# Moving the attention head's input work and its query, key and value preparation to the end of the last peeled step before the loop

A Trainium2 kernel in raw Bass, reviewed for correctness before it was run.

## The reference

~~~python
import numpy as np
import jax
import jax.numpy as jnp
def _softmax(x, axis=-1):
    return jax.nn.softmax(x, axis=axis)
def _gelu(x):
    return jax.nn.gelu(x, approximate=True)
def _silu(x):
    return jax.nn.silu(x)
def _sigmoid(x):
    return jax.nn.sigmoid(x)
def _layernorm(x, axis=-1, eps=1e-05):
    m = jnp.mean(x, axis=axis, keepdims=True)
    v = jnp.var(x, axis=axis, keepdims=True)
    return (x - m) / jnp.sqrt(v + eps)
def _scatter_add(tgt, idx, src, axis=0):
    return tgt.at[idx].add(src)
def _segment_sum(src, seg, n):
    return jax.ops.segment_sum(src, seg, n)
kernel_name = 'mk_adaln_d1_jaxref_r2_01b6d6'
def setup_inputs(seed: int=0):
    np.random.seed(seed)
    _w = jnp.asarray
    def _L0_attn_setup():
        import jax, jax.numpy as jnp
        import numpy as np
        DIMS, HEAD = (512, 16)
        HD = DIMS // HEAD
        MAX_ITER = 3
        B, T = (4, 1024)
        def _ln(x, w, eps=1e-05):
            m = jnp.mean(x, axis=-1, keepdims=True)
            v = jnp.var(x, axis=-1, keepdims=True)
            return (x - m) * jax.lax.rsqrt(v + eps) * w
        key = jax.random.key(seed)
        ks = jax.random.split(key, 10)
        n = lambda k, s: jax.random.normal(k, s, jnp.float32) * 0.02
        z = lambda s: jnp.zeros(s, jnp.float32)
        o = lambda s: jnp.ones(s, jnp.float32)
        return {'x': jax.random.normal(ks[0], (B, T, DIMS), jnp.float32), 'Wq': n(ks[1], (DIMS, DIMS)), 'bq': z((DIMS,)), 'Wk': n(ks[2], (DIMS, DIMS)), 'Wv': n(ks[3], (DIMS, DIMS)), 'bv': z((DIMS,)), 'Wo': n(ks[4], (DIMS, DIMS)), 'bo': z((DIMS,)), 'lna_w': o((DIMS,)), 'lnc_w': o((HD,)), 'lnd_w': o((HD,)), 'Wlq': n(ks[5], (HD, HD)), 'blq': z((HD,)), 'Wlk': n(ks[6], (HD, HD)), 'blk': z((HD,)), 'Wlv': n(ks[7], (HD, HD)), 'blv': z((HD,)), 'temp': jnp.float32(1.0), 'threshold': jnp.float32(0.01), 'factor': jnp.float32(0.1)}
    _L0_attn_in = _L0_attn_setup()
    def _L0_ffn_setup():
        import jax, jax.numpy as jnp
        import numpy as np
        BLOCK_SIZE = 32
        FP6_E2M3_MAX = 7.5
        def _build_fp6_e2m3_grid():
            vals = set()
            for bits in range(64):
                s = bits >> 5 & 1
                e = bits >> 3 & 3
                m = bits & 7
                v = m / 8.0 if e == 0 else (1.0 + m / 8.0) * 2.0 ** (e - 1)
                vals.add(-v if s else v)
            return np.array(sorted(vals), dtype=np.float32)
        _GRID = jnp.asarray(_build_fp6_e2m3_grid())
        def _nearest_on_grid(x, grid):
            idx = jnp.clip(jnp.searchsorted(grid, x), 0, grid.shape[0] - 1)
            idx_lo = jnp.maximum(idx - 1, 0)
            v_hi = grid[idx]
            v_lo = grid[idx_lo]
            return jnp.where(jnp.abs(x - v_lo) <= jnp.abs(x - v_hi), v_lo, v_hi)
        def _mx_quantize(t, eps=1e-30):
            rows, K = t.shape
            blocks = t.reshape(rows, K // BLOCK_SIZE, BLOCK_SIZE)
            scales = jnp.maximum(jnp.max(jnp.abs(blocks), axis=-1) / FP6_E2M3_MAX, eps)
            q = _nearest_on_grid(blocks / scales[..., None], _GRID)
            return (q, scales)
        key = jax.random.key(seed)
        k1, k2, k3 = jax.random.split(key, 3)
        x = jax.random.normal(k1, (8, 4096, 512), dtype=jnp.float32)
        weight = jax.random.normal(k2, (512, 512), dtype=jnp.float32) * 0.02
        bias = jax.random.normal(k3, (512,), dtype=jnp.float32) * 0.02
        return {'x': x, 'weight': weight, 'bias': bias}
    _L0_ffn_in = _L0_ffn_setup()
    _L0_c = _w((lambda *s: np.random.randn(*s).astype(np.float32) * 0.05)(8, 512))
    _L0_wmod = _w((lambda *s: np.random.randn(*s).astype(np.float32) * 0.05)(512, 6 * 512) * 512 ** (-0.5))
    _d = {'L0_attn_x': _L0_attn_in['x'], 'L0_attn_Wq': _L0_attn_in['Wq'], 'L0_attn_bq': _L0_attn_in['bq'], 'L0_attn_Wk': _L0_attn_in['Wk'], 'L0_attn_Wv': _L0_attn_in['Wv'], 'L0_attn_bv': _L0_attn_in['bv'], 'L0_attn_Wo': _L0_attn_in['Wo'], 'L0_attn_bo': _L0_attn_in['bo'], 'L0_attn_lna_w': _L0_attn_in['lna_w'], 'L0_attn_lnc_w': _L0_attn_in['lnc_w'], 'L0_attn_lnd_w': _L0_attn_in['lnd_w'], 'L0_attn_Wlq': _L0_attn_in['Wlq'], 'L0_attn_blq': _L0_attn_in['blq'], 'L0_attn_Wlk': _L0_attn_in['Wlk'], 'L0_attn_blk': _L0_attn_in['blk'], 'L0_attn_Wlv': _L0_attn_in['Wlv'], 'L0_attn_blv': _L0_attn_in['blv'], 'L0_attn_temp': _L0_attn_in['temp'], 'L0_attn_threshold': _L0_attn_in['threshold'], 'L0_attn_factor': _L0_attn_in['factor'], 'L0_ffn_weight': _L0_ffn_in['weight'], 'L0_ffn_bias': _L0_ffn_in['bias'], 'L0_c': _L0_c, 'L0_wmod': _L0_wmod}
    _x0 = _d['L0_attn_x']
    _d['L0_attn_x'] = jax.random.normal(jax.random.fold_in(jax.random.key(seed), 1), (8, 1024, 512), dtype=_x0.dtype)
    del _x0
    return _d
def reference(L0_attn_x, L0_attn_Wq, L0_attn_bq, L0_attn_Wk, L0_attn_Wv, L0_attn_bv, L0_attn_Wo, L0_attn_bo, L0_attn_lna_w, L0_attn_lnc_w, L0_attn_lnd_w, L0_attn_Wlq, L0_attn_blq, L0_attn_Wlk, L0_attn_blk, L0_attn_Wlv, L0_attn_blv, L0_attn_temp, L0_attn_threshold, L0_attn_factor, L0_ffn_weight, L0_ffn_bias, L0_c, L0_wmod):
    def _L0_attn_ref(x, Wq, bq, Wk, Wv, bv, Wo, bo, lna_w, lnc_w, lnd_w, Wlq, blq, Wlk, blk, Wlv, blv, temp, threshold, factor):
        import jax, jax.numpy as jnp
        import numpy as np
        DIMS, HEAD = (512, 16)
        HD = DIMS // HEAD
        MAX_ITER = 3
        B, T = (4, 1024)
        def _ln(x, w, eps=1e-05):
            m = jnp.mean(x, axis=-1, keepdims=True)
            v = jnp.var(x, axis=-1, keepdims=True)
            return (x - m) * jax.lax.rsqrt(v + eps) * w
        Bn, Tn, D = x.shape
        H, hd = (HEAD, HD)
        temp0 = jax.lax.stop_gradient(temp)
        thr = jax.lax.stop_gradient(threshold)
        fac = jax.lax.stop_gradient(factor)
        scale = hd ** (-0.25)
        xn = _ln(x, lna_w)
        q = (xn @ Wq.T + bq) * scale
        k = xn @ Wk.T * scale
        v = xn @ Wv.T + bv
        shp = lambda t: t.reshape(Bn, Tn, H, hd).transpose(0, 2, 1, 3)
        q, k, v = (shp(q), shp(k), shp(v))
        E = H
        sm_scale = 1.0 / float(np.sqrt(hd))
        qcur, kcur, vcur = (q, k, v)
        prev = jnp.zeros_like(q)
        attn_out = jnp.zeros_like(q)
        done = jnp.asarray(False)
        for it in range(MAX_ITER):
            ql = qcur[:, :, :E] @ Wlq.T + blq
            kl = kcur[:, :, :E] @ Wlk.T + blk
            vl = vcur[:, :, :E] @ Wlv.T + blv
            t_it = temp0 + 0.005 * it
            tscale = jnp.where((t_it != 1.0) & (t_it > 0), jax.lax.rsqrt(t_it), 1.0)
            qs = _ln(ql, lnc_w) * tscale
            ks_ = _ln(kl, lnd_w)
            logits = jnp.einsum('bhqd,bhkd->bhqk', qs, ks_) * sm_scale
            ai = jnp.einsum('bhqk,bhkd->bhqd', jax.nn.softmax(logits, axis=-1), vl)
            iter_out = jnp.zeros_like(qcur).at[:, :, :E].set(ai)
            diff = jnp.mean(jnp.abs(iter_out - prev))
            attn_out = jnp.where(done, attn_out, iter_out)
            done = done | (diff < thr + fac * diff) & (it > 0)
            prev = iter_out
            qcur = qcur + iter_out
            kcur, vcur = (kl, vl)
        out = attn_out.transpose(0, 2, 1, 3).reshape(Bn, Tn, D)
        return out @ Wo.T + bo
    def _L0_ffn_ref(x, weight, bias):
        import jax, jax.numpy as jnp
        import numpy as np
        BLOCK_SIZE = 32
        FP6_E2M3_MAX = 7.5
        def _build_fp6_e2m3_grid():
            vals = set()
            for bits in range(64):
                s = bits >> 5 & 1
                e = bits >> 3 & 3
                m = bits & 7
                v = m / 8.0 if e == 0 else (1.0 + m / 8.0) * 2.0 ** (e - 1)
                vals.add(-v if s else v)
            return np.array(sorted(vals), dtype=np.float32)
        _GRID = jnp.asarray(_build_fp6_e2m3_grid())
        def _nearest_on_grid(x, grid):
            idx = jnp.clip(jnp.searchsorted(grid, x), 0, grid.shape[0] - 1)
            idx_lo = jnp.maximum(idx - 1, 0)
            v_hi = grid[idx]
            v_lo = grid[idx_lo]
            return jnp.where(jnp.abs(x - v_lo) <= jnp.abs(x - v_hi), v_lo, v_hi)
        def _mx_quantize(t, eps=1e-30):
            rows, K = t.shape
            blocks = t.reshape(rows, K // BLOCK_SIZE, BLOCK_SIZE)
            scales = jnp.maximum(jnp.max(jnp.abs(blocks), axis=-1) / FP6_E2M3_MAX, eps)
            q = _nearest_on_grid(blocks / scales[..., None], _GRID)
            return (q, scales)
        batch_shape = x.shape[:-1]
        in_features = x.shape[-1]
        x2 = x.astype(jnp.float32).reshape(-1, in_features)
        w2 = weight.astype(jnp.float32)
        xq, xs = _mx_quantize(x2)
        wq, ws = _mx_quantize(w2)
        xd = (xq * xs[..., None]).reshape(x2.shape)
        wd = (wq * ws[..., None]).reshape(w2.shape)
        out = xd @ wd.T + bias
        return out.reshape(*batch_shape, -1)
    x = L0_attn_x
    mod = (_silu(L0_c) @ L0_wmod).reshape(L0_c.shape[0], 6, 1, -1)
    sa, ca, ga, sb, cb, gb = (mod[:, 0], mod[:, 1], mod[:, 2], mod[:, 3], mod[:, 4], mod[:, 5])
    ga = (2 * (ga >= 0) - 1) * jnp.maximum(jnp.abs(ga), 0.25)
    gb = (2 * (gb >= 0) - 1) * jnp.maximum(jnp.abs(gb), 0.25)
    h = _layernorm(x, axis=-1) * (1 + ca) + sa
    x = x + ga * _L0_attn_ref(h, L0_attn_Wq, L0_attn_bq, L0_attn_Wk, L0_attn_Wv, L0_attn_bv, L0_attn_Wo, L0_attn_bo, L0_attn_lna_w, L0_attn_lnc_w, L0_attn_lnd_w, L0_attn_Wlq, L0_attn_blq, L0_attn_Wlk, L0_attn_blk, L0_attn_Wlv, L0_attn_blv, L0_attn_temp, L0_attn_threshold, L0_attn_factor)
    h = _layernorm(x, axis=-1) * (1 + cb) + sb
    x = x + gb * _L0_ffn_ref(h, L0_ffn_weight, L0_ffn_bias)
    return x
_drawn_inputs = setup_inputs
def setup_inputs(seed=0):
    import zlib
    import numpy as np
    out = dict(_drawn_inputs(seed))
    spreads = {'L0_attn_bq': (0.0, 2.0),
     'L0_attn_bv': (0.0, 0.8),
     'L0_attn_bo': (0.0, 0.328),
     'L0_attn_lna_w': (1.0, 0.6),
     'L0_attn_lnc_w': (1.0, 0.6),
     'L0_attn_lnd_w': (1.0, 0.6),
     'L0_attn_blq': (0.0, 0.8),
     'L0_attn_blk': (0.0, 0.8),
     'L0_attn_blv': (0.0, 0.8)}
    factors = {'L0_attn_Wq': 8.0,
     'L0_attn_Wk': 8.0,
     'L0_attn_Wv': 8.0,
     'L0_attn_Wo': 8.0,
     'L0_attn_Wlq': 8.0,
     'L0_attn_Wlk': 8.0,
     'L0_attn_Wlv': 8.0,
     'L0_ffn_bias': 8.0}
    for name, (base, spread) in spreads.items():
        noise = np.random.default_rng([zlib.crc32(name.encode()), seed]).standard_normal(out[name].shape)
        drawn = base * np.exp(spread * noise) if base else spread * noise
        out[name] = jnp.asarray(drawn.astype(out[name].dtype))
    for name, factor in factors.items():
        out[name] = (out[name] * factor).astype(out[name].dtype)
    return out
~~~

## The kernel before

This version passed the check below.

Parts that the change does not touch are left out, as marked.

~~~python
from contextlib import ExitStack
import concourse.bass as bass
from concourse import mybir
F32 = mybir.dt.float32
F32R = mybir.dt.float32r
BF16 = mybir.dt.bfloat16
FP8 = mybir.dt.float8e4
ALU = mybir.AluOpType
ACT = mybir.ActivationFunctionType
AX = mybir.AxisListType.X
B, T, D = 8, 1024, 512
HEADS, HD, E, ITERS = 16, 32, 16, 3
P = 128
NC = D // P
TILES = 4
GROUPS = B * T // (P * TILES)
QB = 32
NB = D // QB
EPS = 1e-5
HALF = 2
BEFORE = ((), (0,), (1,), (2, 3))
AFTER = {0: (0,), 1: (1,), 7: (2, 3), 8: (4,), 9: (5,)}
V, C, SB, GB, GBIAS, CA, SA, GA = range(8)
def build(nc, x, xh, WqT, WkT, WvT, WoT, bo, lna, BDs, rows, columns, masks, w, bias, cT, wmod, ident, out):
    mod_dram = nc.dram_tensor("mod_scratch", (B, 8, D), F32, kind="Internal").ap()
    gbT_dram = nc.dram_tensor("gbT_scratch", (B, P, 8), F32, kind="Internal").ap()
    xg = x.rearrange("b (g p j) d -> (b g) p j d", p=P, j=TILES)
    og = out.rearrange("b (g p j) d -> (b g) p j d", p=P, j=TILES)
    with ExitStack() as ctx:
        def sb(name, shape, dt=F32):
            return ctx.enter_context(nc.sbuf_tensor(name, shape, dt))
        def sem(name):
            return ctx.enter_context(nc.semaphore(name))
        XIN = sb("XIN", [P, TILES, D])
        X1 = sb("X1", [P, 4, TILES, D])
        U = sb("U", [P, 2, TILES, D])
        OUT = sb("OUT", [P, 2, TILES, D])
        Q8 = sb("Q8", [P, 2, HALF, D], FP8)
        XH = sb("XH", [P, 2, NC, D], F32R)
        XL = sb("XL", [P, 2, NC, D], F32R)
        WH = sb("WH", [P, NC, D], F32R)
        WL = sb("WL", [P, NC, D], F32R)
        YT = sb("YT", [P, NC, D])
        v_bc = sb("v_bc", [P, 2, D])
        c_bc = sb("c_bc", [P, 2, D])
        sb_bc = sb("sb_bc", [P, 2, D])
        gbT = sb("gbT", [P, 2, 8])
        bn = sb("bn", [P, 6])
        total = sb("total", [P, TILES])
        negm = sb("negm", [P, 2, TILES])
        ss = sb("ss", [P, TILES])
        sd = sb("sd", [P, 2, TILES])
        eps = sb("eps", [P, 1])
        unused = sb("unused", [P, TILES, D], BF16)
        rstd = sb("rstd", [P, 2, TILES])
        nmr = sb("nmr", [P, 2, TILES])
        amax = sb("amax", [P, 2, HALF * NB])
        s64 = sb("s64", [P, 2, HALF * NB])
        inv = sb("inv", [P, 2, HALF * NB])
        idf = sb("idf", [P, P])
        Wb = sb("Wb", [P, NC, D])
        msp = sb("msp", [P, 5, D])
        row_bc = sb("row_bc", [P, D])
        xs = sb("xs", [P, D])
        hs = sb("hs", [P, D])
        SH = sb("SH", [P, NC, P], F32R)
        SL = sb("SL", [P, NC, P], F32R)
        mv = sb("mv", [P, 2])
        col = sb("col", [P, 24])
        LNC, LND, BLK, BLV, BQ, BV, TEMP, THR, FAC, GM = 0, 1, 2, 3, 4, 8, 12, 13, 14, 16
        aux = sb("aux", [P, 8])
        BD = sb("BD", [P, 4, P])
        bdm = sb("bdm", [P, 2])
        ones = sb("ones", [P, P])
        lrow = sb("lrow", [1, 3, P])
        lsm = sb("lsm", [1, 2])
        mk = sb("mk", [2, P + D])
        early, late = (sb(n, [P, 4, D]) for n in ("early", "late"))
        qT, kT, vT, qc = (early[:, n, :].rearrange("p (c r) -> p c r", c=NC) for n in range(4))
        knT, hT = (late[:, n, :].rearrange("p (c r) -> p c r", c=NC) for n in range(2))
        vn, cur = (late[:, n, :] for n in range(2, 4))
        sq = sb("sq", [P, 2, D])
        kn = sq[:, 0, :]
        ex = sq[:, 0, :].rearrange("p (q c t) -> p q c t", q=4, c=NC)
        lg = sq[:, 1, :].rearrange("p (q c t) -> p q c t", q=4, c=NC)
        eT = sq[:, 1, :].rearrange("p (q c t) -> p q c t", q=4, c=NC)
        st = sb("st", [P, 8, 32])
        prev, att = (sb(n, [P, D]) for n in ("prev", "att"))
        tsc = sb("tsc", [P, 6, ITERS])
        dn = sb("dn", [P, 8])
        mod_w = {2: OUT[:, 0, :, :], 4: OUT[:, 1, :, :], 3: U[:, 0, :, :],
                 5: X1[:, 2, :, :], 1: U[:, 1, :, :], 0: Wb[:]}
        MODS = list(mod_w)
        Wf = X1[:, 3, :, :]
        Wk = OUT[:, 1, :, :]
        mods = {n: YT[0:B, n, :] for n in range(4)} | {4: msp[0:B, 0, :], 5: msp[0:B, 1, :]}
        mrow = [a[0:B, n, :] for a in (early, late) for n in range(4)]
        borow, birow, tmp8 = msp[0:B, 2, :], msp[0:B, 3, :], hs[0:B, :]
        cTs = sb("cTs", [P, NC, B])
        cE = sb("cE", [P, NC, B])
        gbTs = sq[:, 0, 0:8 * B].rearrange("p (b n) -> p b n", n=8)
        ps = ctx.enter_context(nc.psum_tensor("ps", [P, 8, D], F32))
        XT_BANK, OT_BANK, YN_BANK = 0, 2, 4
        ba, bb = ps[:, 6, :], ps[:, 7, :]
        x_loaded, x_loaded_1 = sem("x_loaded"), sem("x_loaded_1")
        v_in = [sem(f"v_in{i}") for i in range(2)]
        c_in = [sem(f"c_in{i}") for i in range(2)]
        sb_in = [sem(f"sb_in{i}") for i in range(2)]
        gb_in = [sem(f"gb_in{i}") for i in range(2)]
        stored = [sem(f"stored{i}") for i in range(2)]
        (x1_done, sum_done, mean_done, ss_done, sd_done, rs_done, nm_done, z_done, u_done, h_done, am_done,
# ... lines 112 to 124 left out
        (exp_c, silu_done, mod_mm, mod_cp, rows_done, rows2_done, gb_mm, gb_cp, wd_done, wt_mm, wt_high,
         wt_low, var_done, std_done, hs_done, hT_mm, hT_cp, q_mm, k_mm, v_mm, q_ready, kT_ready, vT_ready,
         rows_ok, blq_mm, par_done, t_ok, t_sqrt, qc_mm, kc_mm, vn_mm, kv_mm, qc_cp, kc_sq, vn_cp, vq_mm,
         lvar_done, lstd_done, kn_done, knT_mm, knT_cp, lg_mm, sub_done, ex_done, eT_done, pv_mm,
         ai_done, aiT_mm, dsum_done, dsum_mm, stop_done, attT_mm, attT_cp, proj_mm, sxd_done, sxT_mm,
         sxh_cp, sxl_done, sy_mm, head_out) = (sem(n) for n in (
             "exp_c", "silu_done", "mod_mm", "mod_cp", "rows_done", "rows2_done", "gb_mm", "gb_cp",
             "wd_done", "wt_mm", "wt_high", "wt_low", "var_done", "std_done", "hs_done", "hT_mm", "hT_cp",
             "q_mm", "k_mm", "v_mm", "q_ready", "kT_ready", "vT_ready", "rows_ok", "blq_mm", "par_done",
             "t_ok", "t_sqrt", "qc_mm", "kc_mm", "vn_mm", "kv_mm", "qc_cp", "kc_sq", "vn_cp", "vq_mm",
             "lvar_done", "lstd_done", "kn_done", "knT_mm", "knT_cp", "lg_mm", "sub_done", "ex_done",
             "eT_done", "pv_mm", "ai_done", "aiT_mm", "dsum_done", "dsum_mm", "stop_done", "attT_mm",
# ... lines 137 to 142 left out
        class Step:
            def __init__(self, i, off, peeled):
                self.i, self.off, self.peeled = i, off, peeled
            def has(self, k):
                return not self.peeled or 0 <= self.off + k < GROUPS
            def group(self, k=0):
                return 4 * self.i + (self.off + k)
# ... lines 150 to 159 left out
            def place(self, o):
                return 4 * (self.off - 1) + o if not self.peeled else None
            def stores(self, k):
                return 32 * self.i + 16 * ((self.off + k) // 2)
# ... lines 164 to 176 left out
        def _(sp):
# ... lines 178 to 234 left out
            def step(s):
                if s.off == GROUPS - 3:
# ... lines 237 to 239 left out
                    for b in range(B):
                        sp.dma_start(msp[E * b:E * b + E, 0:1, :], mod_dram[b:b + 1, GA:GA + 1, :].to_broadcast([E, 1, D])
                                     ).then_inc(msp2_in, 16)
                        sp.dma_start(msp[E * b:E * b + E, 1:5, :], mod_dram[b:b + 1, 1:5, :].to_broadcast([E, 4, D])
                                     ).then_inc(msp2_in, 16)
                if s.has(3) and not (s.peeled and s.off < -1):
                    sp.wait_ge(x1_done, s.count(2, 1 if s.peeled and s.off == -1 else 2, 2))
                    sp.dma_start(XIN[:], xg[bass.ds(s.group(3), 1)].rearrange("a p j d -> (a p) j d")
                                 ).then_inc(x_loaded, 16)
                if s.off % 2 == 1 and s.off >= 1:
                    if s.has(3):
                        bp = s.parity(3)
# ... lines 252 to 260 left out
                if s.has(-1):
                    sp.wait_ge(o_done, s.count(4, -1, 4))
                    sp.dma_start(og[bass.ds(s.group(-1), 1)].rearrange("a p j d -> (a p) j d"),
                                 OUT[:, s.slot(-1, 2), :, :]).then_inc(stored[s.slot(-1, 2)], 16)
                if s.peeled and s.off == -3:
                    vector_loads()
                if s.peeled and s.off == -1:
                    late_vectors()
                if s.peeled and s.off == 0:
                    sp.wait_ge(q_mm, 1)
                    sp.dma_start(Wb[:], chunked(WvT)).then_inc(wv_in, 16)
# ... lines 272 to 281 left out
        def _(pool):
# ... lines 283 to 285 left out
            nc.gpsimd.memset(att[:], 0.0).then_inc(zeroed, 1)
            nc.gpsimd.memset(tsc[:, 5, 1:ITERS], 1.0).then_inc(zeroed, 1)
            nc.gpsimd.memset(tsc[:, 5, 0:1], 0.0).then_inc(zeroed, 1)
            def spread(a):
                return a.unsqueeze(1).to_broadcast([P, HALF, D])
# ... lines 291 to 304 left out
            def add_attn_bias(s, k):
                bp = s.parity(k)
                pool.wait_ge(v_in[bp], s.arrived(k))
                if s.peeled and s.off + k == 1:
                    pool.wait_ge(x_loaded_1, 16)
                else:
                    pool.wait_ge(x_loaded, 16 if s.peeled and s.off + k == 0 else s.count(16, k, 0))
                if not s.peeled or s.off + k >= 4:
                    pool.wait_ge(o_done, s.count(4, k - 4, 4))
                if s.peeled and s.off + k == 2:
                    pool.wait_ge(mod_mm, 4)
                x_in = X1[:, 1, :, :] if s.peeled and s.off + k == 1 else XIN
                for h in range(2):
                    j = slice(HALF * h, HALF * (h + 1))
# ... lines 319 to 328 left out
        def _(act):
            A = nc.scalar
# ... lines 331 to 337 left out
            def chunked(bank):
                return bank.rearrange("p (c r) -> p c r", c=NC)
            def norm_std(n):
                act.wait_ge(var_done, n + 1)
                A.activation(st[:, 1, n:n + 1], st[:, 0, n:n + 1], ACT.Sqrt).then_inc(std_done, 1)
            def high_parts(s, k, c):
                if c == 0 and (not s.peeled or s.off + k >= 2):
                    act.wait_ge(ot_done, s.count(4, k - 2, 4))
                act.wait_ge(xt_done, s.count(4, k, c + 1))
                A.activation(XH[:, s.slot(k, 2), c, :], ps[:, XT_BANK + c % 2, :],
                             ACT.Identity).then_inc(xh_done, 1)
            def normalise(s, k):
                sl = s.slot(k, 2)
                act.wait_ge(nm_done, s.count(1, k, 1))
                if not s.peeled or s.off + k >= 2:
                    act.wait_ge(xt_done, s.count(4, k - 2, 4))
                for j in range(TILES):
                    A.activation(U[:, sl, j, :], X1[:, s.slot(k, 4), j, :], ACT.Identity,
                                 bias=nmr[:, sl, j:j + 1], scale=rstd[:, sl, j:j + 1]).then_inc(z_done, 1)
            def sums(s, k, h):
                act.wait_ge(x1_done, s.count(2, k, h + 1))
                for j in range(HALF * h, HALF * (h + 1)):
                    A.activation(unused[:, j, :], X1[:, s.slot(k, 4), j, :], ACT.Identity,
                                 accum_out=total[:, j:j + 1]).then_inc(sum_done, 1)
            def deviations(s, k, h):
                sl = s.slot(k, 2)
                if h == 0:
                    act.wait_ge(sum_done, s.count(4, k, 4))
                    A.activation(negm[:, sl, :], total[:], ACT.Identity, scale=-1.0 / D).then_inc(mean_done, 1)
                    act.wait_ge(mean_done, s.count(1, k, 1))
                for j in range(HALF * h, HALF * (h + 1)):
                    A.activation(unused[:, j, :], X1[:, s.slot(k, 4), j, :], ACT.Square, bias=negm[:, sl, j:j + 1],
                                 accum_out=ss[:, j:j + 1]).then_inc(ss_done, 1)
                if h == 1:
                    act.wait_ge(ss_done, s.count(4, k, 4))
                    A.activation(sd[:, sl, :], ss[:], ACT.Sqrt, scale=1.0 / D, bias=eps[:]).then_inc(sd_done, 1)
            def scale_output(s, o):
                bp = s.parity(0)
                if o == 0:
                    act.wait_ge(gb_in[bp], s.arrived(0))
                if not s.peeled or s.off > 0:
                    act.wait_ge(yn_done, s.count(4, -1, o + 1))
                act.wait_ge(ot_done, s.count(4, 0, o + 1))
                A.activation(YT[:, o, :], ps[:, OT_BANK + o % 2, :], ACT.Identity,
                             bias=gbT[:, bp, 4 + o:5 + o], scale=gbT[:, bp, o:o + 1]).then_inc(yt_done, 1)
            def attend(s, n):
                if n == 0:
                    act.wait_ge(qc_mm, s.round())
                    A.activation(qc, chunked(ba), ACT.Identity, bias=aux[:, 0:1]).then_inc(qc_cp, 1)
                    A.activation(sq[:, 0, :], ba, ACT.Square, bias=aux[:, 0:1]).then_inc(qc_cp, 1)
                    act.wait_ge(kc_mm, s.round())
                    A.activation(sq[:, 1, :], bb, ACT.Square).then_inc(kc_sq, 1)
                elif n == 2:
                    act.wait_ge(lvar_done, s.round())
                    A.activation(st[:, 2, :], st[:, 1, :], ACT.Sqrt).then_inc(lstd_done, 1)
                elif n == 3:
                    act.wait_ge(knT_mm, s.round())
                    A.activation(knT, chunked(bb), ACT.Identity, scale=aux[:, 1:2]).then_inc(knT_cp, 1)
                    act.wait_ge(vn_mm, s.round())
                    A.copy(vn, ba).then_inc(vn_cp, 1)
                elif n == 4:
                    act.wait_ge(kv_mm, s.round(2, 1))
                    A.activation(kT, chunked(ba), ACT.Identity, bias=col[:, BLK:BLK + 1]).then_inc(kT_ready, 1)
                    act.wait_ge(kv_mm, s.round(2, 2))
                    A.activation(vT, chunked(bb), ACT.Identity, bias=col[:, BLV:BLV + 1]).then_inc(vT_ready, 1)
                elif n == 10:
                    act.wait_ge(sub_done, s.round())
                    A.activation(ex, lg, ACT.Exp).then_inc(ex_done, 1)
            def before(n):
                if n == 0:
                    act.wait_ge(hT_mm, 1)
                    A.copy(hT, chunked(ba)).then_inc(hT_cp, 1)
                elif n == 2:
                    act.wait_ge(k_mm, 1)
                    A.activation(kT, chunked(ba), ACT.Identity, scale=float(HD) ** -0.25).then_inc(kT_ready, 1)
                elif n == 3:
                    act.wait_ge(v_mm, 1)
                    for c in range(NC):
                        a = A.activation(vT[:, c, :], bb[:, c * P:(c + 1) * P], ACT.Identity,
                                         bias=col[:, BV + c:BV + c + 1])
                    a.then_inc(vT_ready, 1)
            def after(n):
                if n == 0:
                    act.wait_ge(attT_mm, 1)
                    A.copy(hT, chunked(ba)).then_inc(attT_cp, 1)
                elif n == 3:
                    norm_std(2)
                elif n == 4:
                    act.wait_ge(sxT_mm, 1)
                    A.activation(SH[:], chunked(ba), ACT.Identity).then_inc(sxh_cp, 1)
            def step(s):
                if s.has(2):
                    normalise(s, 2)
                if s.peeled and s.off == -2:
                    for k in range(NC):
                        act.wait_ge(wt_mm, k + 1)
                        A.activation(WH[:, k, :], ps[:, 2 + k, :], ACT.Identity).then_inc(wt_high, 1)
                    for i in range(3, 6):
                        copy_mod(i)
                for o in range(NC):
                    if s.has(0):
                        scale_output(s, o)
                    if s.has(1) and o in (1, 2):
                        high_parts(s, 1, 2 * o - 2)
                        high_parts(s, 1, 2 * o - 1)
                    if s.has(3) and o == 3:
                        deviations(s, 3, 1)
                    if s.has(0):
                        if not s.peeled:
                            attend(s, s.place(o))
                        elif s.off == 0:
                            for n in BEFORE[o]:
                                before(n)
                        else:
                            for n in AFTER.get(4 * (s.off - (GROUPS - 3)) + o, ()):
                                after(n)
                    if s.has(3) and o < 2:
                        sums(s, 3, o)
                    elif s.has(3) and o == 2:
                        deviations(s, 3, 0)
                if s.peeled and s.off == -1:
                    act.wait_ge(t_ok, 1)
                    A.activation(tsc[:, 4, :], tsc[:, 3, :], ACT.Sqrt).then_inc(t_sqrt, 1)
                    norm_std(0)
                    norm_std(1)
            steps(act, step)
        @block.tensor
        def _(pe):
            M, TR = nc.tensor.matmul, nc.tensor.transpose
            def modulation(i):
                pe.wait_ge(wmod_in[i], 16)
                if i >= 2:
                    pe.wait_ge(mod_cp, i - 1)
                for k in range(NC):
                    m = M(ps[0:B, i % 2, :], cE[:, k, :], mod_w[MODS[i]][:, k, :], start=k == 0, stop=k == NC - 1)
                m.then_inc(mod_mm, 1)
            def turn(dst, src, signal):
                for k in range(NC):
                    m = TR(dst[:, k * P:(k + 1) * P], src[:, k * P:(k + 1) * P], idf[:])
                m.then_inc(signal, 1)
            pe.wait_ge(silu_done, 1)
            for i in range(3):
                modulation(i)
            pe.wait_ge(small_in, 16)
            pe.wait_ge(wd_done, 2)
            for k in range(NC):
                for c in range(NC):
                    m = TR(ps[:, 2 + k, c * P:(c + 1) * P], Wf[:, c, k * P:(k + 1) * P], idf[:])
                m.then_inc(wt_mm, 1)
            for i in range(3, 6):
                modulation(i)
            pe.wait_ge(rows_done, 1)
            for n in range(8):
                m = TR(bb[:, n * B:(n + 1) * B], mrow[GB + n // 4][:, (n % 4) * P:(n % 4 + 1) * P],
                       idf[0:B, 0:B])
            m.then_inc(gb_mm, 1)
            pe.wait_ge(cleared, 1)
            pe.wait_ge(rows_ok, 2)
            M(ba[:, 0:1], lrow[0:1, 0, :], ones[0:1, 0:1], start=True, stop=True).then_inc(blq_mm, 1)
            def transposes(s, k, c):
                if not s.peeled or s.off + k > 0 or c >= 2:
                    pe.wait_ge(xh_done, s.count(4, k, c - 1))
                    pe.wait_ge(xl_done, s.count(4, k, c - 1))
                else:
                    pe.wait_ge(mod_cp, 6)
                for j in range(TILES):
                    if c == 0 and j % HALF == 0:
                        pe.wait_ge(xd_done, s.count(2, k, j // HALF + 1))
                    m = TR(ps[:, XT_BANK + c % 2, j * P:(j + 1) * P], U[:, s.slot(k, 2), j, c * P:(c + 1) * P], idf[:])
                m.then_inc(xt_done, 1)
            def product(s, o):
                bank = ps[:, OT_BANK + o % 2, :]
                oc = slice(o * P, (o + 1) * P)
                sl = s.slot(0, 2)
                if not s.peeled or s.off > 0 or o >= 2:
                    pe.wait_ge(yt_done, s.count(4, 0, o - 1))
                else:
                    pe.wait_ge(wt_low, NC)
                for k in range(NC):
                    if o == 0:
                        pe.wait_ge(xh_done, s.count(4, 0, k + 1))
                    M(bank, WH[:, k, oc], XH[:, sl, k, :], start=k == 0, stop=False)
                    M(bank, WL[:, k, oc], XH[:, sl, k, :], start=False, stop=False)
                for k in range(NC):
                    if o == 0:
                        pe.wait_ge(xl_done, s.count(4, 0, k + 1))
                    m = M(bank, WH[:, k, oc], XL[:, sl, k, :], start=False, stop=k == NC - 1)
                m.then_inc(ot_done, 1)
            def back(s, k, o):
                pe.wait_ge(yt_done, s.count(4, k, o + 1))
                if not s.peeled or s.off + k > 0 or o >= 2:
                    pe.wait_ge(o_done, s.count(4, k, o - 1))
                for j in range(TILES):
                    m = TR(ps[:, YN_BANK + o % 2, j * P:(j + 1) * P], YT[:, o, j * P:(j + 1) * P], idf[:])
                m.then_inc(yn_done, 1)
            def project(bank, state, dg, row, signal):
                for c in range(NC):
                    r = slice(c * P, (c + 1) * P)
                    M(bank[:, r], ones[0:1, :], lrow[0:1, row, :], start=True, stop=False)
                    m = M(bank[:, r], state[:, c, :], BD[:, dg, :], start=False, stop=True)
                m.then_inc(signal, 1)
            def attend(s, n):
                if n == 0:
                    pe.wait_ge(q_ready, s.round())
                    pe.wait_ge(kT_ready, s.round())
                    M(ba, BD[:, 0, :], qT, start=True, stop=True).then_inc(qc_mm, 1)
                    pe.wait_ge(stop_done, s.round())
                    pe.wait_ge(vT_ready, s.round())
                    project(bb, kT, 2, 1, kc_mm)
                elif n == 1:
                    pe.wait_ge(qc_cp, s.round(2, 2))
                    for c in range(NC):
                        m = M(ba[:, 4 * c:4 * c + 4], sq[:, 0, c * P:(c + 1) * P], col[:, GM:GM + 4],
                              start=True, stop=True)
                    m.then_inc(vq_mm, 1)
# ... lines 553 to 628 left out
            def step(s):
                for o in range(NC):
                    if not s.peeled and 6 <= s.place(o) <= 8:
                        pe.wait_ge(lg_mm, s.round(4, s.place(o) - 5))
                    if s.has(0):
                        product(s, o)
                    if s.has(0) and o > 0:
                        back(s, 0, o - 1)
                    if s.has(0):
                        if not s.peeled:
                            attend(s, s.place(o))
                        elif s.off == 0:
                            for n in BEFORE[o]:
                                before(n)
                        else:
                            for n in AFTER.get(4 * (s.off - (GROUPS - 3)) + o, ()):
                                after(n)
                    if s.has(1) and o in (1, 2):
                        transposes(s, 1, 2 * o - 2)
                        transposes(s, 1, 2 * o - 1)
# ... lines 649 to 652 left out
        def _(dve):
            W_ = nc.vector
            TT, TS, STT, RED, REC = (W_.tensor_tensor, W_.tensor_scalar, W_.scalar_tensor_tensor,
# ... lines 656 to 674 left out
            def temperatures():
                t0, ok, no, t1, rs = (tsc[:, n, :] for n in range(5))
                for it in range(ITERS):
                    link(TS(tsc[:, 0, it:it + 1], col[:, TEMP:TEMP + 1], 0.005 * it, None, ALU.add))
                link(TS(ok, t0, 0.0, None, ALU.is_gt))
                link(TS(no, t0, 1.0, None, ALU.not_equal))
                link(TT(ok, ok, no, ALU.mult))
                link(TS(no, ok, -1.0, 1.0, ALU.mult, ALU.add))
                link(TT(t0, t0, ok, ALU.mult))
                TT(t1, t0, no, ALU.add).then_inc(t_ok, 1)
                dve.wait_ge(t_sqrt, 1)
                link(REC(rs, rs))
                link(TT(rs, rs, ok, ALU.mult))
# ... lines 688 to 733 left out
            def norm(dst, src, n):
# ... lines 735 to 739 left out
                link(TS(dst, src, mv[:, 0:1], st[:, 3, n:n + 1], ALU.subtract, ALU.mult))
            def head_input():
                temperatures()
                dve.wait_ge(zeroed, 5)
# ... lines 744 to 766 left out
            def attend(s, n):
# ... lines 768 to 774 left out
                elif n == 2:
                    dve.wait_ge(lstd_done, s.round())
                    REC(st[:, 3, :], st[:, 2, :]).then_inc(lrs_done, 1)
                    dve.wait_ge(lrs_done, s.round())
                    TS(st[:, 4, 0:16], st[:, 3, 0:16], tsc[:, 4, bass.ds(s.i, 1)], None, ALU.mult)
                    TT(heads(kn), heads(bb), wide16(st[:, 3, 16:32]), ALU.mult).then_inc(kn_done, 1)
                elif n == 9:
# ... lines 782 to 816 left out
                elif n == 14:
# ... lines 818 to 825 left out
                    dve.wait_ge(dn_step, s.round(5, 3))
                    TT(dn[:, 5:6], dn[:, 4:5], tsc[:, 5, bass.ds(s.i, 1)], ALU.mult).then_inc(dn_step, 1)
                    dve.wait_ge(dn_step, s.round(5, 4))
                    TT(dn[:, 6:7], dn[:, 6:7], dn[:, 5:6], ALU.max).then_inc(dn_step, 1)
# ... lines 830 to 837 left out
                    link(TT(hs[:], hs[:], msp[:, 0, :], ALU.mult))
                    link(TT(xs[:], xs[:], hs[:], ALU.add))
                elif n == 2:
                    norm(hs[:], xs[:], 2)
                    link(TT(hs[:], hs[:], msp[:, 1, :], ALU.mult))
                    link(TT(hs[:], hs[:], msp[:, 2, :], ALU.add))
                elif n == 3:
                    quantise(hs[:].unsqueeze(1), 0, NB).then_inc(sxd_done, 1)
                    link(TT(xs[:], xs[:], msp[:, 4, :], ALU.add))
                elif n == 4:
                    dve.wait_ge(sxh_cp, 1)
                    TT(SL[:], chunked(ba), SH[:].bitcast(F32), ALU.subtract).then_inc(sxl_done, 1)
                elif n == 5:
                    dve.wait_ge(sy_mm, 1)
                    link(TT(hs[:], bb, msp[:, 3, :], ALU.mult))
                    TT(xs[:], xs[:], hs[:], ALU.add).then_inc(head_out, 1)
            def low_parts(s, k, c):
                if c == 0 and (not s.peeled or s.off + k >= 2):
                    dve.wait_ge(ot_done, s.count(4, k - 2, 4))
                dve.wait_ge(xh_done, s.count(4, k, c + 1))
                TT(XL[:, s.slot(k, 2), c, :], ps[:, XT_BANK + c % 2, :], XH[:, s.slot(k, 2), c, :].bitcast(F32),
                   ALU.subtract).then_inc(xl_done, 1)
            def scales(s, k):
                sl = s.slot(k, 2)
                dve.wait_ge(sd_done, s.count(1, k, 1))
                REC(rstd[:, sl, :], sd[:, sl, :]).then_inc(rs_done, 1)
                dve.wait_ge(rs_done, s.count(1, k, 1))
                TT(nmr[:, sl, :], negm[:, sl, :], rstd[:, sl, :], ALU.mult).then_inc(nm_done, 1)
            def quantised(s, k, part):
                u = [U[:, s.slot(k, 2), HALF * h:HALF * (h + 1), :].rearrange("p j (n k) -> p (j n) k", k=QB)
                     for h in range(2)]
                q = [Q8[:, h].rearrange("p j (n k) -> p (j n) k", k=QB) for h in range(2)]
                wide = lambda a, h: a[:, h, :].unsqueeze(2).to_broadcast([P, HALF * NB, QB])
                if part == 0:
                    for h in range(2):
                        dve.wait_ge(h_done, s.count(2, k, h + 1))
                        RED(amax[:, h, :], u[h], AX, ALU.max, apply_absolute_value=True).then_inc(am_done, 1)
                    for h in range(2):
                        dve.wait_ge(am_done, s.count(2, k, h + 1))
                        TS(s64[:, h, :], amax[:, h, :], 64.0 / 7.5, 64e-30, ALU.mult, ALU.max).then_inc(s_done, 1)
                    for h in range(2):
                        dve.wait_ge(s_done, s.count(2, k, h + 1))
                        REC(inv[:, h, :], s64[:, h, :]).then_inc(iv_done, 1)
                if part == 1:
                    for h in range(2):
                        dve.wait_ge(gb_mm, 1)
                        dve.wait_ge(iv_done, s.count(2, k, h + 1))
                        TT(q[h], u[h], wide(inv, h), ALU.mult, saturate=False).then_inc(q_done, 1)
                    for h in range(2):
                        dve.wait_ge(gb_mm, 1)
                        dve.wait_ge(q_done, s.count(2, k, h + 1))
                        TT(u[h], q[h], wide(s64, h), ALU.mult).then_inc(xd_done, 1)
            def add_chunk(s, k, o):
                c = slice(o * P, (o + 1) * P)
                if o == 0 and (not s.peeled or s.off + k >= 2):
                    dve.wait_ge(stored[s.slot(k, 2)], s.stores(k))
                dve.wait_ge(yn_done, s.count(4, k, o + 1))
                TT(OUT[:, s.slot(k, 2), :, c], ps[:, YN_BANK + o % 2, :].rearrange("p (j c) -> p j c", j=TILES),
                   X1[:, s.slot(k, 4), :, c], ALU.add).then_inc(o_done, 1)
            def slot(s, o):
                if not s.has(0):
                    return
                if not s.peeled:
                    attend(s, s.place(o))
                elif s.off == 0:
                    for n in BEFORE[o]:
                        before(n)
                else:
                    for n in AFTER.get(4 * (s.off - (GROUPS - 3)) + o, ()):
                        after(n)
            def step(s):
                if s.has(1):
                    quantised(s, 1, 0)
                if s.has(-1):
                    add_chunk(s, -1, 2)
                    add_chunk(s, -1, 3)
                if s.has(2):
                    scales(s, 2)
                if s.peeled and s.off == -2:
                    constants()
                if s.has(1):
                    quantised(s, 1, 1)
                slot(s, 0)
                for o in range(2):
                    if s.has(1):
                        low_parts(s, 1, 2 * o)
                        low_parts(s, 1, 2 * o + 1)
                    if s.has(0):
                        add_chunk(s, 0, o)
                    slot(s, o + 1)
                slot(s, 3)
                if s.peeled and s.off == -1:
                    head_input()
            steps(dve, step)
            add_chunk(Step(0, GROUPS - 1, True), 0, 2)
            add_chunk(Step(0, GROUPS - 1, True), 0, 3)
def kernel(L0_attn_x, L0_attn_Wq, L0_attn_bq, L0_attn_Wk, L0_attn_Wv, L0_attn_bv, L0_attn_Wo, L0_attn_bo,
           L0_attn_lna_w, L0_attn_lnc_w, L0_attn_lnd_w, L0_attn_Wlq, L0_attn_blq, L0_attn_Wlk, L0_attn_blk,
           L0_attn_Wlv, L0_attn_blv, L0_attn_temp, L0_attn_threshold, L0_attn_factor, L0_ffn_weight,
           L0_ffn_bias, L0_c, L0_wmod):
    import numpy as np
    import concourse.bacc as bacc
    from concourse.bass_utils import run_bass_kernel_spmd
    t = lambda a: np.ascontiguousarray(np.asarray(a).T)
    chunks = lambda a: np.asarray(a).reshape(NC, P).T
    four = lambda a: np.tile(np.asarray(a), 4)[:, None]
    down = lambda a: np.full((P, 1), np.asarray(a), np.float32)
    r = np.arange(P)
    odd = (r // E) % 2
    group_mean = (np.equal.outer(r // HD, np.arange(4)) / HD).astype(np.float32)
    parity = np.stack([odd == 0, odd == 1]).astype(np.float32)
    other = np.where(np.stack([odd == 1, odd == 0]), np.float32(-1e30), np.float32(0))
    diagonals = np.zeros((P, 4, P), np.float32)
    for i, a in enumerate((L0_attn_Wlq, L0_attn_Wlk, L0_attn_Wlk, L0_attn_Wlv)):
        for q in range(4):
            diagonals[HD * q:HD * q + HD, i, HD * q:HD * q + HD] = np.asarray(a).T
    arrays = {
        "x": np.asarray(L0_attn_x), "xh": np.ascontiguousarray(np.asarray(L0_attn_x)[:, :E]).reshape(P, D),
        "WqT": t(L0_attn_Wq), "WkT": t(L0_attn_Wk), "WvT": t(L0_attn_Wv), "WoT": t(L0_attn_Wo),
        "bo": np.asarray(L0_attn_bo), "lna": np.asarray(L0_attn_lna_w), "BDs": diagonals,
        "rows": np.stack([np.tile(np.asarray(a), 4) for a in (L0_attn_blq, L0_attn_blk, L0_attn_blv)])[None],
        "columns": np.ascontiguousarray(np.concatenate(
            [four(L0_attn_lnc_w), four(L0_attn_lnd_w), four(L0_attn_blk), four(L0_attn_blv),
             chunks(L0_attn_bq), chunks(L0_attn_bv), down(L0_attn_temp), down(L0_attn_threshold),
             down(L0_attn_factor), down(0), group_mean], axis=1)),
        "masks": np.concatenate([parity] + [other] * 4, axis=1),
        "w": np.asarray(L0_ffn_weight), "bias": np.asarray(L0_ffn_bias), "cT": t(L0_c),
        "wmod": np.asarray(L0_wmod), "ident": np.eye(P, dtype=np.float32),
    }
    nc = bacc.Bacc("TRN2", target_bir_lowering=False, num_devices=1)
    args = {n: nc.dram_tensor("in_" + n, a.shape, mybir.dt.from_np(a.dtype), kind="ExternalInput").ap()
            for n, a in arrays.items()}
    o = nc.dram_tensor("out", (B, T, D), F32, kind="ExternalOutput").ap()
    build(nc, out=o, **args)
    res = run_bass_kernel_spmd(nc, [{"in_" + n: a for n, a in arrays.items()}], core_ids=[0])
    return res.results[0]["out"]
~~~

## The change

The small attention problem for the first 16 tokens is threaded through the pipeline of the quantised linear layer. The change moves `head_input` on the vector engine, with the square roots that the scalar engine supplies for it, from the step at offset -1 to the last slot of the step at offset 0. All four `before` stages go into that slot too, by `BEFORE = ((), (), (), (0, 1, 2, 3))`. The main pipeline can then fill without waiting for the head, which still finishes before the loop's first `attend`.

~~~diff
--- before.py
+++ after.py
@@ -17,9 +17,9 @@
 QB = 32
 NB = D // QB
 EPS = 1e-5
 HALF = 2
-BEFORE = ((), (0,), (1,), (2, 3))
+BEFORE = ((), (), (), (0, 1, 2, 3))
 AFTER = {0: (0,), 1: (1,), 7: (2, 3), 8: (4,), 9: (5,)}
 V, C, SB, GB, GBIAS, CA, SA, GA = range(8)
 def build(nc, x, xh, WqT, WkT, WvT, WoT, bo, lna, BDs, rows, columns, masks, w, bias, cT, wmod, ident, out):
     mod_dram = nc.dram_tensor("mod_scratch", (B, 8, D), F32, kind="Internal").ap()
@@ -441,8 +441,13 @@
                         high_parts(s, 1, 2 * o - 2)
                         high_parts(s, 1, 2 * o - 1)
                     if s.has(3) and o == 3:
                         deviations(s, 3, 1)
+                    if s.peeled and s.off == 0 and o == 3:
+                        act.wait_ge(t_ok, 1)
+                        A.activation(tsc[:, 4, :], tsc[:, 3, :], ACT.Sqrt).then_inc(t_sqrt, 1)
+                        norm_std(0)
+                        norm_std(1)
                     if s.has(0):
                         if not s.peeled:
                             attend(s, s.place(o))
                         elif s.off == 0:
@@ -454,13 +459,8 @@
                     if s.has(3) and o < 2:
                         sums(s, 3, o)
                     elif s.has(3) and o == 2:
                         deviations(s, 3, 0)
-                if s.peeled and s.off == -1:
-                    act.wait_ge(t_ok, 1)
-                    A.activation(tsc[:, 4, :], tsc[:, 3, :], ACT.Sqrt).then_inc(t_sqrt, 1)
-                    norm_std(0)
-                    norm_std(1)
             steps(act, step)
         @block.tensor
         def _(pe):
             M, TR = nc.tensor.matmul, nc.tensor.transpose
@@ -924,11 +924,11 @@
                         low_parts(s, 1, 2 * o + 1)
                     if s.has(0):
                         add_chunk(s, 0, o)
                     slot(s, o + 1)
+                if s.peeled and s.off == 0:
+                    head_input()
                 slot(s, 3)
-                if s.peeled and s.off == -1:
-                    head_input()
             steps(dve, step)
             add_chunk(Step(0, GROUPS - 1, True), 0, 2)
             add_chunk(Step(0, GROUPS - 1, True), 0, 3)
 def kernel(L0_attn_x, L0_attn_Wq, L0_attn_bq, L0_attn_Wk, L0_attn_Wv, L0_attn_bv, L0_attn_Wo, L0_attn_bo,
~~~

## The check

The check is the build for the chip, then a run in the instruction-level simulator with its race detector on. The run must end, and the outputs must be finite and agree with the reference within bounds. The ways it can end:

A. it passes
B. a data race: two accesses to the same memory (SBUF, PSUM or DRAM) that nothing orders, a PSUM bank conflict among them
C. a semaphore race: a wait that different increments can meet, or an increment or clear that is not ordered with a wait and can change what the wait sees
D. deadlock or hang: instructions wait on each other for ever, whether the build finds the cycle, the simulator stops, or the run times out
E. NaN or inf turns up in an output or on the way
F. wrong values: finite, but they differ from the reference by more than the check allows
G. a read of memory that was never written or still holds another tile's data, or an access out of bounds
H. the build refuses the kernel: no space, an operand or instruction that the hardware rules do not allow, or a check of the builder such as low-precision accumulation
I. the chip stops the program with an error

## The review, before the run

`GROUPS` is 16, so the edit touches only peeled offsets -1 and 0. No tile, bank, operand or formula changes. The risk lies in new wait cycles and in orderings that the old position gave for free.

**Deadlock between ACT and DVE.** At offset 0, `o == 3`, ACT now runs `scale_output(s, 3)`, `deviations(s, 3, 1)`, `act.wait_ge(t_ok, 1)`, the two `norm_std` calls, then `before(0..3)`. DVE reaches `head_input()` after `low_parts(s, 1, 0..3)` and `add_chunk(s, 0, 0..1)`.
- `low_parts` needs four `xh_done` of group 1. ACT issues them at `o` 1 and 2, before the `t_ok` wait.
- `add_chunk(s, 0, 1)` needs `yn_done` 2. PE's `back(s, 0, 1)` gives it at `o == 2` once `yt_done` is 2, also ahead of the wait.
- ACT's `scale_output(s, 3)` needs `ot_done` 4. `product(s, 3)` needs only `yt_done` 2. `back(s, 0, 2)` needs `yt_done` 3 and `o_done` 1, which `add_chunk(s, 0, 0)` supplies.

No edge leads from these back to `head_input`.

**Deadlock through Pool and SP.** ACT's group-3 statistics now precede the head work, so they need `x1_done` of group 3 and hence the XIN load. SP issues that load at offset 0 before `sp.wait_ge(q_mm, 1)`. Its guard is `x1_done` of group 2, from the step before. Pool needs no `o_done` below group 4. The group-4 load waits behind `q_mm`, but nothing at offset 0 needs it.

**PE prelude.** PE waits `rows_ok` 2 before its steps. If `head_input` supplied it, the old version would have hung: at offset -1 DVE ran `low_parts` first, which needs PE's steps. So it comes from earlier code.

**The four stages back to back.** By the visible readers, hT and k pass through `ba`, and v through `bb`. ACT takes 0, 2, 3 in order, waiting `hT_mm`, `k_mm`, `v_mm`. SP refills `Wb` only after `q_mm`. All engines share the `BEFORE` table, so their stage order agrees and each increment still occurs once.

**Buffers.**
- `Wk` lies in `OUT[:, 1]`. Group 1 first writes that slot at offset 1 after `yn_done`, which PE gives after its k matmuls in program order.
- qT, kT, vT and hT overlay the modulation rows, and are now written later than before.
- `col` for ACT's v bias remains covered by the `t_ok` wait before `before(3)`.
- Banks 0 to 5 belong to the main pipeline; the head uses 6 and 7.
- `st` and `tsc` pass between ACT and DVE through `var_done`/`std_done` and `t_ok`/`t_sqrt`, unchanged.
- `tsc[:, 4]` is used in the loop after DVE has finished `head_input`.

**Least trusted place.** Previously, everything in `head_input` also preceded PE's `before(0)` indirectly. DVE's `scales(s, 2)` came later, ACT's `normalise(s, 2)` waited `nm_done`, and `back(s, 0, 0)` waited `yt_done`. That path now precedes `head_input`, so only direct semaphores such as `hs_done` remain. The critical case is the `ba[:, 0:1]` result signalled by `blq_mm`. If DVE reads it after signalling `hs_done`, and PE does not wait `par_done`, the hT transpose into `ba` would race. Those lines are not shown. The dedicated `par_done`, listed just after `blq_mm`, suggests the reuse is guarded or the read is earlier. Later consumers of aux and BD follow `q_ready`, which DVE would signal after `head_input`.

**Numerics.** The same operations run on the same operands; only their schedule differs.

Chances: A 0.74, B 0.10, C 0.02, D 0.07, E 0.01, F 0.03, G 0.01, H 0.01, I 0.01.

Forecast: A

## The result

The version passed the check.

## Which parts matter

Each of these was run through the same check:

- the change without its part at lines 21 to 21 (from `BEFORE = ((), (0,), (1,), (2, 3))`) of the kernel before: deadlocked ("DeadlockException: Deadlock detected! / simulate(): machine quiescent with 37 timeline(s) still parked — deadlock: /   core 0 I-107: parked on SemWait { wait: SyncWait { sync_type: semaphore, id: 181, ant_name: Some("q_mm"), wait_mode: sem_ge_imm, wait_value: Some(1), wait_reg: None }, receive_overhead_ns: 0 }")
- the change without its part at lines 445 to 445 (from `if s.has(0):`) of the kernel before: deadlocked ("DeadlockException: Deadlock detected! / simulate(): machine quiescent with 22 timeline(s) still parked — deadlock: /   core 0 I-107: parked on SemWait { wait: SyncWait { sync_type: semaphore, id: 181, ant_name: Some("q_mm"), wait_mode: sem_ge_imm, wait_value: Some(1), wait_reg: None }, receive_overhead_ns: 0 }")
- the change without its part at lines 458 to 462 (from `if s.peeled and s.off == -1:`) of the kernel before: deadlocked ("DeadlockException: Deadlock detected! / simulate(): machine quiescent with 30 timeline(s) still parked — deadlock: /   core 0 I-107: parked on SemWait { wait: SyncWait { sync_type: semaphore, id: 181, ant_name: Some("q_mm"), wait_mode: sem_ge_imm, wait_value: Some(1), wait_reg: None }, receive_overhead_ns: 0 }")

## Why

In the lines shown, the move does not deadlock because ACT, DVE and PE now meet the head work after the calls at offset 0 that the others need to reach it. Three runs with one part left out deadlocked, so none of these three parts can be left out alone.

**ACT against DVE, the old block.** `t_ok` is raised inside `temperatures()`, which `head_input()` calls. On DVE that call now follows `low_parts(s, 1, 0)` to `low_parts(s, 1, 3)` at offset 0. Each of those waits for `xh_done`, raised by `high_parts` on ACT at `o` 1 and 2.

With the old ACT block also kept, ACT stops at `act.wait_ge(t_ok, 1)` at the end of offset -1. Its `high_parts` for group 1 stand later, at offset 0. DVE stops in `low_parts(s, 1, 0)`, ahead of the `head_input()` that would raise `t_ok`. ACT waits for DVE and DVE for ACT, and that run deadlocked. The accepted version reaches the wait only at `o == 3`, after all four `high_parts`.

**The square roots.** Without the new ACT block nothing in the lines shown raises `t_sqrt`, so `dve.wait_ge(t_sqrt, 1)` inside `temperatures()` never ends. That run deadlocked too. The block must also stand ahead of `for n in BEFORE[o]:` on ACT. `before(0)` waits for `hT_mm`, which by the names depends on the head's result, so placing the block after it should hang. That slip was not run.

**PE and the table.** With the old `BEFORE`, PE meets `before(0)` at `o == 1`, ahead of `transposes(s, 1, 0)` in the same pass. If that stage waits for `head_input`'s result, as `hs_done` suggests, PE never issues the transposes. ACT then stops in `high_parts` on `xt_done`, and DVE in `low_parts` on `xh_done`, ahead of `head_input()`. The run with the old table deadlocked. PE's wait is in a line left out, so this cycle is inferred. In the new table, all transposes of group 1 precede `before(0)`.

All three messages list a wait on `q_mm`, the semaphore of `sp.wait_ge(q_mm, 1)`. That fits as a consequence: the query product, which by its name raises `q_mm`, is never reached.

**The other waits before the head.** `add_chunk(s, 0, 1)` needs `back(s, 0, 1)`, which PE runs at `o == 2`. `product(s, 3)` needs two `yt_done`, and `back(s, 0, 2)` needs three plus one `o_done`. The ACT and DVE calls that supply these precede the head work. SP issues the load of group 3 before its wait on `q_mm`, so ACT's statistics for that group are not held up by that wait.

**Reused memory.** `Wk` shares `OUT[:, 1]`. The pipeline's first `add_chunk` there is for group 1 at offset 1, after `yn_done` from transposes that PE issues after the offset-0 stages. The head uses banks `ba` and `bb`, 6 and 7. The pipeline's named banks are 0 to 5.

**What is not settled.** The race detector reported nothing, but the lines that order `ba[:, 0:1]` against the later use of `ba` are left out. Leaving out either of DVE's two edits was not run. No time is shown, so a gain from the move is not shown either.

## On a chip

The PSUM page of the Trainium skill states that two engines on one bank and quadrant at once raise an error on the chip, with no arbitration. The simulator's race detector found no such pair, but no chip run is shown. Nothing shown says whether the new placement is faster.

## The review in hindsight

The forecast was right. The deciding step was the walk through ACT and DVE at offset 0: "ACT issues them at `o` 1 and 2, before the `t_ok` wait", with the `yn_done`, `yt_done` and `o_done` counts that follow. The run that kept the old ACT block shows how this order fails when the wait comes earlier.

The review took the new `BEFORE` table as given and did not work out why it had to change together with `head_input`. The old table puts PE's `before(0)` ahead of `transposes(s, 1, 0)`, which DVE's `low_parts` needs in order to reach the moved call. That gap did not affect the forecast.

It gave a race more weight than a deadlock, 0.10 against 0.07. All three shown partial versions deadlocked. Its doubt about `ba[:, 0:1]` concerned lines left out; the race detector reported nothing there.

## What to carry to other kernels

When work that several engines share moves from one pipeline step to another, move every engine's share together, and list for each engine what stands before its wait and before the increment that meets it. Here three different parts of one such move each deadlocked the kernel when left out. A semaphore printed in a deadlock message may lie downstream of the cycle: find the cycle by placing waiter and holder in each engine's program order.
